# A change to a kernel

A Trainium2 kernel in raw Bass. Each change is traced through the code before it is run; then its result is given, and at the end why.

## The reference

~~~python
import numpy as np
import jax
import jax.numpy as jnp
def _softmax(x, axis=-1):
    return jax.nn.softmax(x, axis=axis)
def _gelu(x):
    return jax.nn.gelu(x, approximate=True)
def _silu(x):
    return jax.nn.silu(x)
def _sigmoid(x):
    return jax.nn.sigmoid(x)
def _layernorm(x, axis=-1, eps=1e-05):
    m = jnp.mean(x, axis=axis, keepdims=True)
    v = jnp.var(x, axis=axis, keepdims=True)
    return (x - m) / jnp.sqrt(v + eps)
def _scatter_add(tgt, idx, src, axis=0):
    return tgt.at[idx].add(src)
def _segment_sum(src, seg, n):
    return jax.ops.segment_sum(src, seg, n)
kernel_name = 'mk_recurrent_d1_jaxref_r8_f1a464'
def setup_inputs(seed: int=0):
    np.random.seed(seed)
    _w = jnp.asarray
    def _L0_attn_setup():
        import jax, jax.numpy as jnp
        import numpy as np
        HIDDEN = 256
        HEADS = 16
        HEAD_DIM = HIDDEN // HEADS
        NEG = -10000000000.0
        key = jax.random.key(seed)
        k1, k2, k3 = jax.random.split(key, 3)
        x = jax.random.normal(k1, (2, 256, HIDDEN), dtype=jnp.float32)
        w_qkv = jax.random.normal(k2, (HIDDEN, 3 * HIDDEN), dtype=jnp.float32) / np.sqrt(HIDDEN)
        w_out = jax.random.normal(k3, (HIDDEN, HIDDEN), dtype=jnp.float32) / np.sqrt(HIDDEN)
        return {'x': x, 'w_qkv': w_qkv, 'w_out': w_out}
    _L0_attn_in = _L0_attn_setup()
    def _L0_ffn_setup():
        import jax, jax.numpy as jnp
        import numpy as np
        N_BLOCKS = 6
        DIM = 256
        HIDDEN = 4 * DIM
        LN_EPS = 1e-05
        W_SCALE = 0.02
        def _block(x, w1, b1, w2, b2):
            h = jax.nn.gelu(jnp.einsum('bsd,hd->bsh', x, w1) + b1, approximate=False)
            return jnp.einsum('bsh,dh->bsd', h, w2) + b2 + x
        def _layernorm(x, g, b):
            mu = jnp.mean(x, axis=-1, keepdims=True)
            var = jnp.mean(jnp.square(x - mu), axis=-1, keepdims=True)
            return (x - mu) * jax.lax.rsqrt(var + LN_EPS) * g + b
        key = jax.random.key(seed)
        ks = jax.random.split(key, 4)
        x = jax.random.normal(ks[0], (4, 256, DIM), dtype=jnp.float32)
        W1 = jax.random.normal(ks[1], (N_BLOCKS, HIDDEN, DIM), dtype=jnp.float32) * W_SCALE
        B1 = jnp.zeros((N_BLOCKS, HIDDEN), dtype=jnp.float32)
        W2 = jax.random.normal(ks[2], (N_BLOCKS, DIM, HIDDEN), dtype=jnp.float32) * W_SCALE
        B2 = jnp.zeros((N_BLOCKS, DIM), dtype=jnp.float32)
        LN_G = jnp.ones((N_BLOCKS - 1, DIM), dtype=jnp.float32)
        LN_B = jnp.zeros((N_BLOCKS - 1, DIM), dtype=jnp.float32)
        return {'x': x, 'W1': W1, 'B1': B1, 'W2': W2, 'B2': B2, 'LN_G': LN_G, 'LN_B': LN_B}
    _L0_ffn_in = _L0_ffn_setup()
    _d = {'L0_attn_x': _L0_attn_in['x'], 'L0_attn_w_qkv': _L0_attn_in['w_qkv'], 'L0_attn_w_out': _L0_attn_in['w_out'], 'L0_ffn_W1': _L0_ffn_in['W1'], 'L0_ffn_B1': _L0_ffn_in['B1'], 'L0_ffn_W2': _L0_ffn_in['W2'], 'L0_ffn_B2': _L0_ffn_in['B2'], 'L0_ffn_LN_G': _L0_ffn_in['LN_G'], 'L0_ffn_LN_B': _L0_ffn_in['LN_B']}
    _x0 = _d['L0_attn_x']
    _d['L0_attn_x'] = jax.random.normal(jax.random.fold_in(jax.random.key(seed), 1), (4, 1024, 256), dtype=_x0.dtype)
    del _x0
    return _d
def reference(L0_attn_x, L0_attn_w_qkv, L0_attn_w_out, L0_ffn_W1, L0_ffn_B1, L0_ffn_W2, L0_ffn_B2, L0_ffn_LN_G, L0_ffn_LN_B):
    def _L0_attn_ref(x, w_qkv, w_out):
        import jax, jax.numpy as jnp
        import numpy as np
        HIDDEN = 256
        HEADS = 16
        HEAD_DIM = HIDDEN // HEADS
        NEG = -10000000000.0
        b, s, _ = x.shape
        qkv = x @ w_qkv
        qkv = qkv.reshape(b, s, 3, HEADS, HEAD_DIM)
        q, k, v = (qkv[:, :, 0], qkv[:, :, 1], qkv[:, :, 2])
        scale = jnp.sqrt(jnp.float32(HEAD_DIM)).astype(x.dtype)
        q = q / scale
        scores = jnp.einsum('bqhd,bkhd->bhqk', q, k)
        causal_mask = jnp.arange(s)[:, None] >= jnp.arange(s)[None, :]
        scores = jnp.where(causal_mask[None, None], scores, NEG)
        attn = jax.nn.softmax(scores, axis=-1)
        out = jnp.einsum('bhqk,bkhd->bqhd', attn, v).reshape(b, s, HIDDEN)
        return out @ w_out
    def _L0_ffn_ref(x, W1, B1, W2, B2, LN_G, LN_B):
        import jax, jax.numpy as jnp
        import numpy as np
        N_BLOCKS = 6
        DIM = 256
        HIDDEN = 4 * DIM
        LN_EPS = 1e-05
        W_SCALE = 0.02
        def _block(x, w1, b1, w2, b2):
            h = jax.nn.gelu(jnp.einsum('bsd,hd->bsh', x, w1) + b1, approximate=False)
            return jnp.einsum('bsh,dh->bsd', h, w2) + b2 + x
        def _layernorm(x, g, b):
            mu = jnp.mean(x, axis=-1, keepdims=True)
            var = jnp.mean(jnp.square(x - mu), axis=-1, keepdims=True)
            return (x - mu) * jax.lax.rsqrt(var + LN_EPS) * g + b
        for i in range(N_BLOCKS):
            x = _block(x, W1[i], B1[i], W2[i], B2[i])
            if i < N_BLOCKS - 1:
                x = _layernorm(x, LN_G[i], LN_B[i])
        return x
    x = L0_attn_x
    xn = _layernorm(x, axis=-1)
    s = _L0_attn_ref(xn, L0_attn_w_qkv, L0_attn_w_out)
    g = _silu(_L0_ffn_ref(xn, L0_ffn_W1, L0_ffn_B1, L0_ffn_W2, L0_ffn_B2, L0_ffn_LN_G, L0_ffn_LN_B))
    x = x + s * g
    return x
_drawn_inputs = setup_inputs
def setup_inputs(seed=0):
    import zlib
    import numpy as np
    out = dict(_drawn_inputs(seed))
    spreads = {'L0_ffn_B1': (0.0, 0.8),
     'L0_ffn_B2': (0.0, 0.363),
     'L0_ffn_LN_G': (1.0, 0.568),
     'L0_ffn_LN_B': (0.0, 0.443)}
    factors = {}
    for name, (base, spread) in spreads.items():
        noise = np.random.default_rng([zlib.crc32(name.encode()), seed]).standard_normal(out[name].shape)
        drawn = base * np.exp(spread * noise) if base else spread * noise
        out[name] = jnp.asarray(drawn.astype(out[name].dtype))
    for name, factor in factors.items():
        out[name] = (out[name] * factor).astype(out[name].dtype)
    return out
~~~

## The kernel

This version passes the check below. Parts that the changes do not touch are left out, as marked.

~~~python
from contextlib import ExitStack
import concourse.bass as bass
from concourse import mybir
F32 = mybir.dt.float32
F32R = mybir.dt.float32r
BF16 = mybir.dt.bfloat16
ALU = mybir.AluOpType
ACT = mybir.ActivationFunctionType
AX_X = mybir.AxisListType.X
P = 128
BATCH, SEQ, DIM = 4, 1024, 256
TOK = BATCH * SEQ
HEADS, HD = 16, 16
HALVES = DIM // P
GT = 512
TILES = GT // P
GROUPS = TOK // GT
PAIRS = GROUPS // 2
BLOCKS = 6
HID = 4 * DIM
CH = HID // P
EPS = 1e-5
HG = 4
QT = SEQ // P
BANK = 512
PARTS = 2
STACK = 3 * HD
ROWS = STACK + PARTS
# ... lines 29 to 38 stand in the diff
        self.nc, self.ctx = nc, ctx
    def sb(self, name, shape, dt=F32):
        return self.ctx.enter_context(self.nc.sbuf_tensor(name, shape, dt))
    def ps(self, name, shape, dt=F32):
        return self.ctx.enter_context(self.nc.psum_tensor(name, shape, dt))
    def sem(self, name):
        return self.ctx.enter_context(self.nc.semaphore(name))
def max_pieces():
    pieces = []
    for qt in range(QT):
        for half in range(1 + qt // HG):
            keys = min(P * (qt + 1) - BANK * half, BANK)
            columns = min(BANK // keys, PAIR)
            pieces += [(qt, half, c, columns, keys) for c in range(0, PAIR, columns)]
    return pieces
PIECES = max_pieces()
NP = len(PIECES)
TURN_AFTER = 4
STORES = 2 * PARTS * 16
def lay_out_stacks(sp, scratch, ones, n, laid):
    bt, hg = divmod(n, HG)
    for to, src, order in ((scratch["sq"], scratch["q"], (0, 0, 1)), (scratch["sk"], scratch["k"], (0, 1, 0))):
        for side in range(2):
            first = HG * HD * hg + PAIR * HD * side
            for r, part in enumerate(order):
                rows = src[first:first + PAIR * HD, part, SEQ * bt:SEQ * (bt + 1)].rearrange("(c d) n -> d c n", d=HD)
                sp.dma_start(to[n, SIDE * side + r * HD:SIDE * side + (r + 1) * HD, :, :], rows).then_inc(laid, 16)
    for side in range(2):
        to = scratch["sk"][n, SIDE * side + STACK:SIDE * side + ROWS, :, :].rearrange("a c (t q) -> a (c t) q", q=P)
        sp.dma_start(to, ones[:].broadcast_to([PARTS, PAIR * QT, P])).then_inc(laid, 16)
LAYING = 2 * 2 * 3 + 2
def load_stacks(sp, scratch, to_q, to_k, n, loaded):
    for to, src in ((to_q, scratch["sq"]), (to_k, scratch["sk"])):
# ... lines 72 to 77 stand in the diff
    sp.dma_start(keep["vb"][(AHEAD + bt) % 2], scratch["v"][bt]).then_inc(keep["v_loaded"][bt % 2], 16)
def augment(nc, pool, keep, n):
    bt, hg = divmod(n, HG)
    pool.wait_ge(keep["v_loaded"][bt % 2], 16 * (bt // 2 + 1))
    values = keep["vb"][(AHEAD + bt) % 2][:, :, HG * HD * hg:HG * HD * (hg + 1)].rearrange("p t (h d) -> p t h d", d=HD)
    nc.gpsimd.tensor_copy(keep["va"][n % 2][:, :, :, 0:HD], values).then_inc(keep["v_ready"], 1)
class MaxSearch:
    def __init__(s, nc, b, scratch, keep):
        s.nc, s.scratch = nc, scratch
# ... lines 87 to 93 left out
        s.loaded = [b.sem(f"x_loaded{u}") for u in range(2)]
        s.done, s.maxed = b.sem("x_done"), b.sem("x_maxed")
        s.chain, s.nm_ready, s.stored = b.sem("x_chain"), b.sem("x_nm_ready"), b.sem("x_stored")
        s.visits = []
        for m in range(N_GROUPS):
            for p in range(NP):
                s.visits.append((m, p))
                if m and p == TURN_AFTER:
                    s.visits.append((m - 1, NP))
        s.visits.append((N_GROUPS - 1, NP))
        s.at = {visit: i for i, visit in enumerate(s.visits)}
    def of_side(s, m, side):
        return s.apart[m % 2] if side and m < AHEAD else s.q[m % 2]
# ... lines 107 to 112 stand in the diff
            sp.dma_start(s.k[m % 2][rows, :, :].bitcast(F32), s.scratch["sk"][m, rows, :, :]).then_inc(s.loaded[m % 2], 16)
    def store(s, sp, m):
        sp.wait_ge(s.maxed, 2 * s.at[m, NP] + 2)
        for part in range(PARTS):
            for side in range(2):
                first = part * HG * QT + side * PAIR * QT
                row = SIDE * side + STACK + part
                to = s.scratch["sq"][m, row:row + 1, :, :].rearrange("a c (t q) -> a (c t) q", q=P)
                sp.dma_start(to, s.nmt[first:first + PAIR * QT, :]).then_inc(s.stored, 16)
    def pe_visit(s, pe, s_ps, v, whole):
        m, p = s.visits[v]
        if p == NP:
            pe.wait_ge(s.nm_ready, m + 1)
            pe.wait_ge(s.maxed, 2 * v)
# ... lines 127 to 133 stand in the diff
                if c == 0 and v:
                    pe.wait_ge(s.maxed, 2 * v - 1 + side)
                rows = slice(0, P) if whole else slice(SIDE * side, SIDE * side + STACK)
                i = s.nc.tensor.matmul(s_ps[:, side, c * keys:(c + 1) * keys], s.of_side(m, side)[rows, first + c, qt * P:(qt + 1) * P],
                                       s.k[m % 2][rows, first + c, half * BANK:half * BANK + keys], start=True, stop=True)
        i.then_inc(s.done, 1)
    def dve_visit(s, dve, s_ps, v):
        m, p = s.visits[v]
        dve.wait_ge(s.done, v + 1)
        if p == NP:
            if m:
                dve.wait_ge(s.stored, STORES * m)
            s.nc.vector.tensor_copy(s.nmt[:], s_ps[0:PARTS * HG * QT, 0, 0:P]).then_inc(s.maxed, 2)
            return
        qt, half, first, columns, keys = PIECES[p]
        mx = s.mx[m % 2]
        if qt // HG != half:
            s.nc.vector.reduce_max(mx[:, half, first::PAIR, qt], s_ps[:, :, 0:keys], AX_X).then_inc(s.maxed, 2)
# ... lines 152 to 160 left out
    def dve_negate(s, dve, m, step):
        mx, nc = s.mx[m % 2], s.nc
        flat = mx[:, 0, :, :].rearrange("p h t -> p (h t)")
        if step == 0:
            dve.wait_ge(s.maxed, 2 * s.at[m, NP - 1] + 2)
            nc.vector.tensor_tensor(mx[:, 0, :, QT // 2:QT], mx[:, 0, :, QT // 2:QT], mx[:, 1, :, QT // 2:QT], ALU.max).then_inc(s.chain, 1)
        elif step == 1:
            dve.wait_ge(s.chain, 2 * m + 1)
            nc.vector.tensor_scalar(s.nm[:, 0, :].bitcast(F32R), flat, -1.0, None, ALU.mult).then_inc(s.chain, 1)
        else:
            dve.wait_ge(s.chain, 2 * m + 2)
            nc.vector.scalar_tensor_tensor(s.nm[:, 1, :].bitcast(F32R), flat, -1.0, s.nm[:, 0, :], ALU.mult, ALU.subtract).then_inc(s.nm_ready, 1)
def weight_piece(sp, keep, w1t, w2t, i, g, loaded):
    w1v = w1t.rearrange("i (c p) h -> i p c h", p=P)
    sp.dma_start(keep["raw1"][g % 2], w1v[i][:, :, P * g:P * (g + 1)]).then_inc(loaded[g % 2], 16)
    sp.dma_start(keep["raw2"][g % 2], w2t[i, P * g:P * (g + 1), :]).then_inc(loaded[g % 2], 16)
def split_piece(nc, dve, keep, par, g, high, high_count):
# ... lines 178 to 181 left out
    nc.vector.tensor_copy(w2h[:, g, :], raw2).then_inc(high, 1)
    dve.wait_ge(high, high_count)
# ... lines 184 to 188 left out
def store_part(sp, scratch, keep, g, m):
    rows = scratch["q" if m < 2 else "k"][P * (m % 2):P * (m % 2) + P]
    sp.dma_start(rows[:, :, GT * g:GT * (g + 1)], part_tile(keep, g % 2, m).bitcast(F32)).then_inc(keep["part_stored"][g % 2][m], 16)
def project(nc, x, wqkv, w1t, w2t, scratch, keep):
    xres, ident = keep["xres"], keep["ident"]
    with ExitStack() as ctx:
# ... lines 195 to 199 left out
        part = [[part_tile(keep, u, m) for m in range(4)] for u in range(2)]
# ... lines 201 to 208 left out
        w_loaded, w_high, w_split = b.sem("p_w_loaded"), b.sem("p_w_high"), b.sem("p_w_split")
        x_loaded = [b.sem(f"p_x_loaded{g}") for g in range(GROUPS)]
        stats_done, mean_done, var_ready = b.sem("p_stats_done"), b.sem("p_mean_done"), b.sem("p_var_ready")
        rstd_ready, normed = b.sem("p_rstd_ready"), b.sem("p_normed")
        transposed, high_done, low_done = b.sem("p_transposed"), b.sem("p_high_done"), b.sem("p_low_done")
        qk_done, part0_done, part1_done = b.sem("p_qk_done"), b.sem("p_part0_done"), b.sem("p_part1_done")
        part_stored = keep["part_stored"]
        v_stored = [b.sem(f"p_v_stored{u}") for u in range(2)]
        v_done, v_copied = b.sem("p_v_done"), b.sem("p_v_copied")
        ident_ready, half_ready = b.sem("p_ident_ready"), b.sem("p_half_ready")
        piece_loaded = [b.sem(f"p_piece_loaded{u}") for u in range(2)]
        piece_high, piece_split = b.sem("p_piece_high"), b.sem("p_piece_split")
        block = ctx.enter_context(nc.Block())
        @block.sync
        def _(sp):
            xg = x.rearrange("(g j p) d -> g p j d", p=P, j=TILES)
            def load_x(g):
                sp.dma_start(xres[:, TILES * g:TILES * (g + 1), :], xg[g]).then_inc(x_loaded[g], 16)
# ... lines 227 to 233 left out
            def store_values(g):
                first = TILES * (g % 2)
# ... lines 236 to 268 left out
        def _(dve):
# ... lines 270 to 288 left out
            def low(g):
                dve.wait_ge(high_done, g + 1)
                if g >= 2:
                    dve.wait_ge(v_done, g - 1)
                nc.vector.tensor_tensor(gtl[g % 2][:], tr_ps[:], gth[g % 2][:].bitcast(F32), ALU.subtract).then_inc(low_done, 1)
            def split_low(g, m):
                to = part[g % 2][m]
# ... lines 296 to 320 left out
        def _(act):
            def high(g):
                act.wait_ge(transposed, g + 1)
                if g >= 2:
                    act.wait_ge(v_done, g - 1)
                nc.scalar.activation(gth[g % 2][:], tr_ps[:], ACT.Copy).then_inc(high_done, 1)
            def part0(g, m):
# ... lines 328 to 330 left out
                nc.scalar.activation(part[g % 2][m][:, 0, :], qk_ps[m][:], ACT.Copy,
                                     scale=0.25 if m < 2 else 1.0).then_inc(part0_done, 1)
# ... lines 333 to 345 left out
        def _(pe):
# ... lines 347 to 357 left out
            for g in range(GROUPS):
# ... lines 359 to 374 left out
                for j in range(TILES):
                    for c in range(HALVES):
                        for t, w in ((gth, wh), (gth, wl), (gtl, wh)):
                            first = c == 0 and t is gth and w is wh
# ... lines 379 to 382 left out
def mlp(nc, w1t, w2t, b1, b2, ln_g, ln_b, scratch, keep, search):
    xres, ident = keep["xres"], keep["ident"]
    sq, sk = stack_views(keep["sq"]), stack_views(keep["sk"])
# ... lines 386 to 388 left out
    LAST = GROUPS * (BLOCKS - 1)
    NORMED = LAST
    with ExitStack() as ctx:
# ... lines 392 to 408 left out
        s_ps = b.ps("m_s_ps", [P, 2, BANK])
# ... lines 410 to 419 left out
        tanh_done, gated = b.sem("m_tanh_done"), b.sem("m_gated")
# ... lines 421 to 502 left out
        def _(act):
            act.preload_act_table(ACT.Gelu)
            def high(t):
                act.wait_ge(transposed, t + 1)
                nc.scalar.activation(xth[t % 2][:], tr_ps[:], ACT.Copy).then_inc(xth_done, 1)
# ... lines 508 to 533 left out
        def _(dve):
# ... lines 535 to 541 left out
            def epilogue(t, k):
# ... lines 543 to 549 left out
                        nc.vector.scalar_tensor_tensor(xx, keep["tanh"], 1.0, xx, ALU.add, ALU.mult).then_inc(gated, 1)
# ... lines 551 to 561 left out
                elif k == 4:
                    dve.wait_ge(mean_done, t + 1)
                    nc.vector.tensor_scalar(var[:], mv[:, :, 1], EPS, None, ALU.add).then_inc(var_ready, 1)
# ... lines 565 to 579 left out
            for n in range(CHUNKS):
# ... lines 581 to 585 left out
                nc.vector.tensor_tensor(hidl[n % 4][:], hid[n % 2][:], hidh[n % 4][:].bitcast(F32), ALU.subtract).then_inc(low_done, 1)
# ... lines 587 to 645 left out
def attention_steps():
    def part(kt, col=0):
        half = kt // HG
# ... lines 649 to 653 left out
STEPS = attention_steps()
NS = len(STEPS)
FOURS = 3
NU = 2 * NS
LAST_STEP = [FOURS, NS - 1]
DIAGONALS = [[col for half, kt, lo, _, col in parts if P * kt == lo] for parts in STEPS]
SELECTS = sum(len(d) for d in DIAGONALS)
LAST_KEYS = (2, 7)
BUFS = 3
LATE = 2
# ... lines 664 to 687 stand in the diff
    AT = {}
    for v in VISITS:
        AT.setdefault((NS * (N_GROUPS - 2) - 2) * (v - VISITS[0]) // len(VISITS), []).append(v)
    with ExitStack() as ctx:
        b = Bufs(nc, ctx)
# ... lines 693 to 743 stand in the diff
                n, step = divmod(at, NS)
                for v in AT.get(at - 1, ()):
                    m, p = search.visits[v]
                    if p == NP:
# ... lines 748 to 775 stand in the diff
                    if i == 0:
                        pool.wait_ge(exp_done, NU * n + 2 * step + 2)
                    diag = prob[at % BUFS][:, :, col:col + P]
                    nc.gpsimd.affine_select(out=diag, in_=diag, compare_op=ALU.is_ge, fill=0.0, base=0,
                                            pattern=[[0, HG], [1, P]], channel_multiplier=-1).then_inc(masked, 1)
# ... lines 781 to 797 stand in the diff
            for at in range(ALL):
                n, step = divmod(at, NS)
                for u in range(2):
                    act.wait_ge(st_done, NU * n + 2 * step + u + 1)
                    if u == 0 and at >= BUFS:
                        act.wait_ge(av_done, at - BUFS + 1)
                    by_side = prob[at % BUFS][:].rearrange("p (s c) n -> p s c n", s=2)
                    if step == FOURS:
                        to, scores = by_side[:, :, :, BANK // 2 * u:BANK // 2 * (u + 1)], st_ps[u][:].rearrange("p s (c n) -> p s c n", c=PAIR)
                    else:
# ... lines 808 to 841 stand in the diff
                    if v == VISITS[-2]:
                        for step in range(3):
                            search.dve_negate(dve, N_GROUPS - 1, step)
                for half in range(2):
# ... lines 846 to 853 stand in the diff
                    dve.wait_ge(wo_loaded, 16)
                    nc.vector.tensor_copy(woh[:], wo_raw[:]).then_inc(wo_high, 1)
                if at == GATE_AT + 1:
                    dve.wait_ge(wo_high, 1)
                    nc.vector.tensor_tensor(wol[:], wo_raw[:], woh[:].bitcast(F32), ALU.subtract).then_inc(wo_split, 1)
# ... lines 859 to 871 stand in the diff
                for _, kt, lo, hi, col in STEPS[step][u:u + 1] if four else STEPS[step]:
                    for c in range(PAIR) if four else (u,):
                        for side in range(2):
                            rows = slice(SIDE * side, SIDE * side + ROWS)
                            first = BANK // 2 * c if four else col
                            i = nc.tensor.matmul(st_ps[u][:, side, first:first + hi - lo], ks[n % 2][rows, c, kt * P:(kt + 1) * P],
                                                 qs[n % 2][rows, c, lo:hi], start=True, stop=True)
                i.then_inc(st_done, 1)
            def values(at):
                n, step = divmod(at, NS)
                if DIAGONALS[step]:
                    pe.wait_ge(masked, SELECTS * n + sum(len(d) for d in DIAGONALS[:step + 1]))
                else:
                    pe.wait_ge(exp_done, NU * n + 2 * step + 2)
                if step == 0:
                    pe.wait_ge(keep["v_ready"], n + 1)
                for half, kt, lo, hi, col in STEPS[step]:
                    if kt == 0 and n:
                        pe.wait_ge(o_copied, 2 * n + half - 1)
                    last = LAST_KEYS[half]
                    for j in range(HG):
                        i = nc.tensor.matmul(o_ps[half][2 * HD * j:2 * HD * (j + 1), lo - BANK * half:hi - BANK * half], va[n % 2][:, kt, j, :],
                                             prob[at % BUFS][:, j, col:col + hi - lo], start=(kt == 0), stop=(kt == last), skip_group_check=True)
# ... lines 895 to 902 stand in the diff
                if i >= 2:
                    pe.wait_ge(mixed, i - 1)
                for c in range(HALVES):
                    for t, w in ((onh, woh), (onh, wol), (onl, woh)):
                        m = nc.tensor.matmul(s_ps[:, i % 2, 0:DIM], t[half][:, c, P * j:P * (j + 1)], w[:, c, :],
                                             start=(c == 0 and t is onh and w is woh), stop=(c == HALVES - 1 and t is onl))
                m.then_inc(proj_done, 1)
            seen, projected = VISITS[0], 0
            for at in range(END):
                n, step = divmod(at, NS)
# ... lines 913 to 915 left out
                for v in visits[0:1]:
                    if projected:
                        pe.wait_ge(mixed, projected)
# ... lines 919 to 926 left out
                for i in TILES_AT.get(at, ()):
                    project_tile(i, seen)
                    projected = i + 1
def gated_block(nc, x, wqkv, wout, w1t, b1, w2t, b2, ln_g, ln_b, out):
    scratch = {
        "q": nc.dram_tensor("q_parts", [DIM, PARTS, TOK], F32, kind="Internal").ap(),
        "k": nc.dram_tensor("k_parts", [DIM, PARTS, TOK], F32, kind="Internal").ap(),
# ... lines 934 to 939 stand in the diff
        apart = [b.sb(f"apart{u}", [P, PAIR * SEQ], F32R) for u in range(2)]
        shared = [b.sb(f"shared{n}", [P, HALVES * HID], F32R) for n in range(4)]
        keep = {
            "ident": b.sb("ident", [P, P]), "mhalf": b.sb("mhalf", [P, TILES]), "causal": b.sb("causal", [P, BANK]),
            "ones": b.sb("ones", [PARTS, 1, P]),
            "sq": shared[0:2], "sk": shared[2:4],
            "mq": [b.sb(f"mq{u}", [P, PAIR * SEQ], F32R) for u in range(2)],
            "mk": [b.sb(f"mk{u}", [P, PAIR * SEQ], F32R) for u in range(2)],
            "vb": [v[:].rearrange("p (t n) -> p t n", n=DIM).bitcast(F32) for v in apart],
            "va": [b.sb(f"va{u}", [P, QT, HG, 2 * HD]) for u in range(2)],
            "xres": b.sb("xres", [P, TOK // P, DIM]),
            "qk_loaded": [b.sem(f"qk_loaded{u}") for u in range(2)], "ones_loaded": b.sem("ones_loaded"),
            "v_loaded": [b.sem(f"v_loaded{u}") for u in range(2)], "laid": b.sem("laid"), "v_ready": b.sem("v_ready"),
            "part_stored": [[b.sem(f"part_stored{u}{m}") for m in range(4)] for u in range(2)],
        }
# ... lines 955 to 995 left out
~~~

## The check

Each version is built for the chip and then run in the instruction-level simulator with its race detector on. The run must end, and the outputs must be finite and agree with the reference within bounds. A version can fail by a data race, a semaphore race, a deadlock, NaN or inf, wrong values, a read of memory that it has not written, or a refusal by the build. The simulator fills memory that was never written with NaN and refuses most reads of bytes that still belong to an earlier tile.

## Change 1, to the kernel above

~~~diff
--- before.py
+++ after.py
@@ -29,10 +29,11 @@
 SIDE = P // 2
 PAIR = 2
 N_GROUPS = BATCH * HG
-AHEAD = 9
+AHEAD = 10
 LOADS = 4
-MOVES = 2 * HG
-TILE_BUFS = 4
+RELOADS = 3
+FLAT = 2 * HG * SEQ // P
+PAIR_BUFS = 3
 NEG = -1.0e30
 class Bufs:
     def __init__(self, nc, ctx):
@@ -72,6 +73,12 @@
         for side in range(2):
             rows = slice(SIDE * side, SIDE * side + ROWS)
             sp.dma_start(to[rows, :, :].bitcast(F32), src[n, rows, :, :]).then_inc(loaded, 16)
+def reload_k(sp, scratch, to_k, n, loaded):
+    rows = slice(0, SIDE + STACK)
+    sp.dma_start(to_k[rows, :, :].bitcast(F32), scratch["sk"][n, rows, :, :]).then_inc(loaded, 16)
+def reload_q(sp, scratch, to_q, n, loaded):
+    for rows in (slice(0, SIDE + STACK), slice(SIDE + STACK, SIDE + ROWS)):
+        sp.dma_start(to_q[rows, :, :].bitcast(F32), scratch["sq"][n, rows, :, :]).then_inc(loaded, 16)
 def stack_views(tensors):
     return [t[:].rearrange("p (c n) -> p c n", n=SEQ) for t in tensors]
 def load_values(sp, scratch, keep, bt):
@@ -107,6 +114,11 @@
     def load(s, sp, m):
         if m >= 2:
             sp.wait_ge(s.done, s.at[m - 2, NP - 1] + 1)
+        if m >= AHEAD:
+            rows = slice(0, SIDE + STACK)
+            sp.dma_start(s.q[m % 2][rows, :, :].bitcast(F32), s.scratch["sq"][m, rows, :, :]).then_inc(s.loaded[m % 2], 16)
+            sp.dma_start(s.k[m % 2][rows, :, :].bitcast(F32), s.scratch["sk"][m, rows, :, :]).then_inc(s.loaded[m % 2], 16)
+            return
         for side in range(2):
             rows = slice(SIDE * side, SIDE * side + STACK)
             sp.dma_start(s.of_side(m, side)[rows, :, :].bitcast(F32), s.scratch["sq"][m, rows, :, :]).then_inc(s.loaded[m % 2], 16)
@@ -127,7 +139,7 @@
             s.nc.tensor.transpose(s_ps[0:PARTS * HG * QT, 0, 0:P], s.nm[:].rearrange("p a m -> p (a m)"), s.ident[:]).then_inc(s.done, 1)
             return
         if p == 0:
-            pe.wait_ge(s.loaded[m % 2], LOADS * 16 * (m // 2 + 1))
+            pe.wait_ge(s.loaded[m % 2], 16 * sum(LOADS if i < AHEAD else 2 for i in range(m % 2, m + 1, 2)))
         qt, half, first, columns, keys = PIECES[p]
         for c in range(columns):
             for side in range(2):
@@ -664,24 +676,36 @@
 ALL = NS * N_GROUPS
 N_TILES = TOK // P
 GATE_AT = 2 * NS
-def part_copied_at(n, half):
+PAIR_DELAYS = {"gather": 4, "invert": 8, "keep": 9, "spread": 11,
+               ("divide", 0): 15, ("high", 0): 15, ("low", 0): 17, ("divide", 1): 18, ("high", 1): 18, ("low", 1): 20}
+NEAR_DELAYS = {"gather": 3, "invert": 5, "keep": 6, "spread": 7,
+               ("divide", 0): 10, ("high", 0): 10, ("low", 0): 11, ("divide", 1): 11, ("high", 1): 11, ("low", 1): 13}
+def copied_at(n, half):
     return NS * n + LAST_STEP[half] + LATE
-def part_schedule():
-    moves, stages, tiles = {}, {}, {}
-    for n in range(N_GROUPS):
-        last = n == N_GROUPS - 1
-        for half in range(2):
-            at = part_copied_at(n, half)
-            moves.setdefault(at + 1, []).append((n, half))
-            if n % 2:
-                for stage, delay in enumerate((2, 2, 3) if last else (4, 5, 7)):
-                    stages.setdefault(at + delay, []).append((n, half, stage))
-            if n % HG == HG - 1:
+def output_schedule():
+    stages, tiles = {}, {}
+    for n in range(N_GROUPS - 1):
+        at = copied_at(n, 1)
+        stages.setdefault(at + 1, []).append((n, "store"))
+        if n % 2:
+            for stage, delay in (NEAR_DELAYS if n == N_GROUPS - 3 else PAIR_DELAYS).items():
+                stages.setdefault(at + delay, []).append((n, stage))
+        if n % HG == HG - 1:
+            for half in range(2):
                 for j in range(TILES):
-                    tiles.setdefault(at + (4 + j if last else 8 + 3 * half + 2 * j), []).append(QT * (n // HG) + TILES * half + j)
-    return moves, stages, tiles
-MOVES_AT, STAGES_AT, TILES_AT = part_schedule()
-END = max(TILES_AT) + 4
+                    tiles.setdefault(at + 19 + 8 * half + 2 * j, []).append(QT * (n // HG) + TILES * half + j)
+    for half in range(2):
+        at = copied_at(N_GROUPS - 1, half)
+        stages.setdefault(at + 1, []).append((N_GROUPS - 1, ("store", half)))
+        stages.setdefault(at + 2, []).append((N_GROUPS - 1, ("load", half)))
+        for j in range(TILES):
+            tiles.setdefault(at + (6 if half == 0 else 5) + j, []).append(N_TILES - QT + TILES * half + j)
+    return stages, tiles
+STAGES_AT, TILES_AT = output_schedule()
+NORMED = N_GROUPS - 2
+LAST_HALF_AT = copied_at(N_GROUPS - 1, 0) + 4
+LAST_CHUNK_AT = copied_at(N_GROUPS - 1, 1) + 3
+END = max(TILES_AT) + 5
 def attend(nc, x, wout, out, scratch, keep, search):
     xres = keep["xres"]
     VISITS = range(search.at[AHEAD, 0], len(search.visits))
@@ -693,51 +717,79 @@
         qs, ks = stack_views(keep["sq"]), stack_views(keep["sk"])
         va = keep["va"]
         prob = [b.sb(f"a_prob{u}", [P, HG, BANK]) for u in range(BUFS)]
-        oout = [b.sb(f"a_oout{half}", [P, BANK]) for half in range(2)]
-        num = [b.sb(f"a_num{half}", [P, BANK]) for half in range(2)]
-        den = [b.sb(f"a_den{half}", [P, BANK]) for half in range(2)]
+        oout = [b.sb(f"a_oout{u}", [P, SEQ]) for u in range(2)]
+        num = [b.sb(f"a_num{u}", [P, SEQ]) for u in range(2)]
+        flat, den = b.sb("a_flat", [P, FLAT]), b.sb("a_den", [P, SEQ])
         onh = [b.sb(f"a_onh{half}", [P, HALVES, BANK], F32R) for half in range(2)]
         onl = [b.sb(f"a_onl{half}", [P, HALVES, BANK], F32R) for half in range(2)]
         wo_raw = b.sb("a_wo_raw", [P, HALVES, DIM])
         woh, wol = b.sb("a_woh", [P, HALVES, DIM], F32R), b.sb("a_wol", [P, HALVES, DIM], F32R)
-        xt = [b.sb(f"a_xt{c}", [P, DIM]) for c in range(TILE_BUFS)]
-        res = [b.sb(f"a_res{c}", [P, DIM]) for c in range(TILE_BUFS)]
-        tanh = b.sb("a_tanh", [P, TILES, DIM])
+        xt = [b.sb(f"a_xt{c}", [P, 2, DIM]) for c in range(PAIR_BUFS)]
+        res = [b.sb(f"a_res{c}", [P, 2, DIM]) for c in range(PAIR_BUFS)]
+        tanh = den[:].rearrange("p (t n) -> p t n", n=DIM)
         st_ps = [b.ps(f"a_st_ps{u}", [P, 2, BANK]) for u in range(2)]
         s_ps = b.ps("a_s_ps", [P, 2, BANK])
         o_ps = [b.ps(f"a_o_ps{u}", [P, BANK]) for u in range(2)]
         st_done, exp_done, masked, av_done = b.sem("a_st_done"), b.sem("a_exp_done"), b.sem("a_masked"), b.sem("a_av_done")
         o_copied = b.sem("a_o_copied")
-        moved = [b.sem(f"a_moved{half}") for half in range(2)]
+        o_stored = [b.sem(f"a_o_stored{u}") for u in range(2)]
+        num_loaded, flat_loaded, inv_stored, inv_loaded = b.sem("a_num_loaded"), b.sem("a_flat_loaded"), b.sem("a_inv_stored"), b.sem("a_inv_loaded")
+        last_loaded, last_inverted, chunk_high = [b.sem(f"a_last_loaded{half}") for half in range(2)], b.sem("a_last_inverted"), b.sem("a_chunk_high")
         inverted, divided, high_done, normed = b.sem("a_inverted"), b.sem("a_divided"), b.sem("a_high_done"), b.sem("a_normed")
         wo_loaded, wo_high, wo_split = b.sem("a_wo_loaded"), b.sem("a_wo_high"), b.sem("a_wo_split")
         tanh_done, gated = b.sem("a_tanh_done"), b.sem("a_gated")
         proj_done, mixed, added = b.sem("a_proj_done"), b.sem("a_mixed"), b.sem("a_added")
-        x_loaded = [b.sem(f"a_x_loaded{c}") for c in range(TILE_BUFS)]
-        stored = [b.sem(f"a_stored{c}") for c in range(TILE_BUFS)]
+        x_loaded = [b.sem(f"a_x_loaded{c}") for c in range(PAIR_BUFS)]
+        stored = [b.sem(f"a_stored{c}") for c in range(PAIR_BUFS)]
         block = ctx.enter_context(nc.Block())
         @block.sync
         def _(sp):
-            def move(n, half):
-                sp.wait_ge(o_copied, 2 * n + half + 1)
-                if n and n % 2 == 0:
-                    sp.wait_ge(normed, n - 1 + half)
-                for j in range(HG):
-                    to = slice(HG * HD * (n % 2) + HD * j, HG * HD * (n % 2) + HD * (j + 1))
-                    for part, row in ((num, 2 * HD * j), (den, 2 * HD * j + HD)):
-                        sp.dma_start(part[half][to, :], oout[half][row:row + HD, :]).then_inc(moved[half], 16)
-            def load_x(i):
-                c = i % TILE_BUFS
-                if i >= TILE_BUFS:
-                    sp.wait_ge(added, i - TILE_BUFS + 1)
-                sp.dma_start(xt[c][:], x[P * i:P * (i + 1), :]).then_inc(x_loaded[c], 16)
-            def store(i):
-                c = i % TILE_BUFS
-                sp.wait_ge(added, i + 1)
-                sp.dma_start(out[P * i:P * (i + 1), :], res[c][:]).then_inc(stored[c], 16)
+            def rows_of(n, first, columns):
+                heads = scratch["o"][n - 1:n + 1, :, columns].rearrange("g (j r) n -> (g j) r n", r=2 * HD)
+                return heads[:, first:first + HD, :]
+            def store_outputs(n, columns):
+                sp.dma_start(scratch["o"][n, :, columns], oout[n % 2][:, columns]).then_inc(o_stored[n % 2], 16)
+            def gather(n):
+                pair = n // 2
+                for u in range(2):
+                    sp.wait_ge(o_stored[u], 16 * (pair + 1))
+                if pair:
+                    sp.wait_ge(inv_stored, 16 * pair)
+                sp.dma_start(flat[:], rows_of(n, HD, slice(0, SEQ))[:, 0, :].rearrange("h (c t) -> h c t", t=FLAT)).then_inc(flat_loaded, 16)
+                if pair >= 2:
+                    sp.wait_ge(normed, 2 * (pair - 1))
+                sp.dma_start(num[pair % 2][:], rows_of(n, 0, slice(0, SEQ))).then_inc(num_loaded, 16)
+            def keep_inverse(n):
+                sp.wait_ge(inverted, n // 2 + 1)
+                sp.dma_start(scratch["inv"][n // 2].rearrange("h (c t) -> (h c) t", t=FLAT), flat[:]).then_inc(inv_stored, 16)
+            def spread(n):
+                pair = n // 2
+                sp.wait_ge(inv_stored, 16 * (pair + 1))
+                if pair:
+                    sp.wait_ge(divided, 2 * pair)
+                else:
+                    sp.wait_ge(gated, 1)
+                sp.dma_start(den[:], scratch["inv"][pair].rearrange("h (o n) -> h o n", o=1).broadcast_to([2 * HG, HD, SEQ])).then_inc(inv_loaded, 16)
+            def load_last(half):
+                columns = slice(BANK * half, BANK * (half + 1))
+                sp.wait_ge(o_stored[0], 16 * (N_GROUPS // 2))
+                sp.wait_ge(o_stored[1], 16 * (N_GROUPS // 2 + half))
+                if half == 0:
+                    sp.wait_ge(normed, NORMED)
+                sp.dma_start(den[:, columns], rows_of(N_GROUPS - 1, HD, columns)).then_inc(last_loaded[half], 16)
+                sp.dma_start(num[1][:, columns], rows_of(N_GROUPS - 1, 0, columns)).then_inc(last_loaded[half], 16)
+            def load_x(p):
+                c = p % PAIR_BUFS
+                if p >= PAIR_BUFS:
+                    sp.wait_ge(added, 2 * (p - PAIR_BUFS) + 2)
+                sp.dma_start(xt[c][:], x[2 * P * p:2 * P * (p + 1), :].rearrange("(t p) d -> p t d", p=P)).then_inc(x_loaded[c], 16)
+            def store(p):
+                c = p % PAIR_BUFS
+                sp.wait_ge(added, 2 * p + 2)
+                sp.dma_start(out[2 * P * p:2 * P * (p + 1), :].rearrange("(t p) d -> p t d", p=P), res[c][:]).then_inc(stored[c], 16)
             sp.dma_start(wo_raw[:], wout.rearrange("(c p) n -> p c n", p=P)).then_inc(wo_loaded, 16)
-            for i in range(TILE_BUFS):
-                load_x(i)
+            for p in range(PAIR_BUFS):
+                load_x(p)
             load_values(sp, scratch, keep, 1)
             searched = []
             for at in range(END):
@@ -748,28 +800,51 @@
                         search.store(sp, m)
                     if p == NP - 1 and m + 2 < N_GROUPS:
                         searched.append(m + 2)
-                if step in (1, FOURS + 1, NS - 2) and searched:
+                if step in (FOURS, NS - 2) and searched:
                     search.load(sp, searched.pop(0))
-                if step == 0:
-                    if n and n + 1 < N_GROUPS:
+                if step in (0, 1) and n and n + 1 < N_GROUPS:
+                    loaded = keep["qk_loaded"][(n + 1) % 2]
+                    if step == 0:
                         sp.wait_ge(st_done, NU * n)
+                        reload_k(sp, scratch, ks[(n + 1) % 2], n + 1, loaded)
+                    else:
                         sp.wait_ge(search.stored, STORES * (n + 2))
-                        load_stacks(sp, scratch, qs[(n + 1) % 2], ks[(n + 1) % 2], n + 1, keep["qk_loaded"][(n + 1) % 2])
+                        reload_q(sp, scratch, qs[(n + 1) % 2], n + 1, loaded)
                 if step == 3 and n:
                     bt = n // HG + 1
                     if n % HG == 0 and 2 <= bt < BATCH:
                         sp.wait_ge(keep["v_ready"], n)
                         load_values(sp, scratch, keep, bt)
-                for n, half in MOVES_AT.get(at, ()):
-                    move(n, half)
-                for i in TILES_AT.get(at - 2, ()):
-                    store(i)
-                    if i + TILE_BUFS < N_TILES:
-                        load_x(i + TILE_BUFS)
-            for c in range(TILE_BUFS):
-                sp.wait_ge(stored[c], 16 * (N_TILES // TILE_BUFS))
+                for n, stage in STAGES_AT.get(at, ()):
+                    if stage == "store":
+                        sp.wait_ge(o_copied, 2 * n + 2)
+                        store_outputs(n, slice(0, SEQ))
+                    elif stage == "gather":
+                        gather(n)
+                    elif stage == "keep":
+                        keep_inverse(n)
+                    elif stage == "spread":
+                        spread(n)
+                    elif stage[0] == "store":
+                        sp.wait_ge(o_copied, 2 * n + stage[1] + 1)
+                        store_outputs(n, slice(BANK * stage[1], BANK * (stage[1] + 1)))
+                    elif stage[0] == "load":
+                        load_last(stage[1])
+                for i in TILES_AT.get(at - 3, ()):
+                    if i % 2:
+                        store(i // 2)
+                        if i // 2 + PAIR_BUFS < N_TILES // 2:
+                            load_x(i // 2 + PAIR_BUFS)
+            for c in range(PAIR_BUFS):
+                sp.wait_ge(stored[c], 16 * len(range(c, N_TILES // 2, PAIR_BUFS)))
         @block.gpsimd
         def _(pool):
+            def high(n, half):
+                columns = slice(BANK * half, BANK * (half + 1))
+                pool.wait_ge(divided, n // 2 * 2 + half + 1)
+                if n >= HG:
+                    pool.wait_ge(proj_done, QT * (n // HG - 1) + TILES * (half + 1))
+                nc.gpsimd.tensor_copy(onh[half][:, n % HG // 2, :], num[n // 2 % 2][:, columns]).then_inc(high_done, 1)
             for at in range(END):
                 n, step = divmod(at, NS)
                 for i, col in enumerate(DIAGONALS[step] if at < ALL else ()):
@@ -781,17 +856,16 @@
                 if step == 5 and n and n + 1 < N_GROUPS:
                     pool.wait_ge(av_done, NS * n)
                     augment(nc, pool, keep, n + 1)
-                for n, half, stage in STAGES_AT.get(at, ()):
-                    if stage == 1:
-                        pool.wait_ge(divided, n // 2 * 2 + half + 1)
-                        if n >= HG:
-                            pool.wait_ge(proj_done, QT * (n // HG - 1) + TILES * (half + 1))
-                        nc.gpsimd.tensor_copy(onh[half][:, n % HG // 2, :], num[half][:]).then_inc(high_done, 1)
+                for n, stage in STAGES_AT.get(at, ()):
+                    if stage[0] == "high":
+                        high(n, stage[1])
+                if at == LAST_HALF_AT:
+                    high(N_GROUPS - 1, 0)
                 for i in TILES_AT.get(at - 1, ()):
-                    c = i % TILE_BUFS
+                    c, t = i // 2 % PAIR_BUFS, i % 2
                     pool.wait_ge(mixed, i + 1)
-                    pool.wait_ge(x_loaded[c], 16 * (i // TILE_BUFS + 1))
-                    nc.gpsimd.tensor_tensor(res[c][:], res[c][:], xt[c][:], ALU.add).then_inc(added, 1)
+                    pool.wait_ge(x_loaded[c], 16 * (i // 2 // PAIR_BUFS + 1))
+                    nc.gpsimd.tensor_tensor(res[c][:, t, :], res[c][:, t, :], xt[c][:, t, :], ALU.add).then_inc(added, 1)
         @block.scalar
         def _(act):
             act.preload_act_table(ACT.Exp)
@@ -808,34 +882,49 @@
                         to, scores = by_side[:, :, u, :], st_ps[u][:]
                     nc.scalar.activation(to, scores, ACT.Exp).then_inc(exp_done, 1)
                 if at == GATE_AT:
-                    nc.scalar.activation(tanh[:], xres[:, N_TILES - TILES:N_TILES, :], ACT.Tanh, scale=0.5).then_inc(tanh_done, 1)
+                    nc.scalar.activation(tanh, xres[:, N_TILES - TILES:N_TILES, :], ACT.Tanh, scale=0.5).then_inc(tanh_done, 1)
+            act.wait_ge(proj_done, N_TILES - QT)
+            for c in range(TILES):
+                act.wait_ge(divided, NORMED + c + 2)
+                nc.scalar.activation(onh[1][:, 1, P * c:P * (c + 1)], num[1][:, BANK + P * c:BANK + P * (c + 1)], ACT.Copy).then_inc(chunk_high, 1)
         @block.vector
         def _(dve):
             def copy_o(n, half):
                 dve.wait_ge(av_done, NS * n + LAST_STEP[half] + 1)
-                if n:
-                    dve.wait_ge(moved[half], 16 * MOVES * n)
-                nc.vector.tensor_copy(oout[half][:], o_ps[half][:]).then_inc(o_copied, 1)
-            def normalise(n, half, stage):
-                count = n // 2 * 2 + half + 1
-                if stage == 0:
-                    dve.wait_ge(moved[half], 16 * MOVES * (n + 1))
-                    nc.vector.reciprocal(den[half][:], den[half][:]).then_inc(inverted, 1)
-                elif stage == 1:
-                    dve.wait_ge(inverted, count)
-                    nc.vector.tensor_tensor(num[half][:], num[half][:], den[half][:], ALU.mult).then_inc(divided, 1)
-                else:
-                    fh = n % HG // 2
-                    dve.wait_ge(high_done, count)
-                    nc.vector.tensor_tensor(onl[half][:, fh, :], num[half][:], onh[half][:, fh, :].bitcast(F32), ALU.subtract).then_inc(normed, 1)
+                if n >= 2:
+                    dve.wait_ge(o_stored[n % 2], 16 * (n // 2))
+                nc.vector.tensor_copy(oout[n % 2][:, BANK * half:BANK * (half + 1)], o_ps[half][:]).then_inc(o_copied, 1)
+            def invert(n):
+                dve.wait_ge(flat_loaded, 16 * (n // 2 + 1))
+                nc.vector.reciprocal(flat[:], flat[:]).then_inc(inverted, 1)
+            def divide(n, half):
+                columns = slice(BANK * half, BANK * (half + 1))
+                values = num[n // 2 % 2][:, columns]
+                dve.wait_ge(num_loaded, 16 * (n // 2 + 1))
+                dve.wait_ge(inv_loaded, 16 * (n // 2 + 1))
+                nc.vector.tensor_tensor(values, values, den[:, columns], ALU.mult).then_inc(divided, 1)
+            def low(n, half):
+                columns, fh = slice(BANK * half, BANK * (half + 1)), n % HG // 2
+                dve.wait_ge(high_done, n // 2 * 2 + half + 1)
+                nc.vector.tensor_tensor(onl[half][:, fh, :], num[n // 2 % 2][:, columns], onh[half][:, fh, :].bitcast(F32), ALU.subtract).then_inc(normed, 1)
+            def invert_last(half, columns, nth):
+                dve.wait_ge(last_loaded[half], 32)
+                nc.vector.reciprocal(den[:, columns], den[:, columns]).then_inc(last_inverted, 1)
+            def divide_last(columns, nth):
+                dve.wait_ge(last_inverted, nth)
+                nc.vector.tensor_tensor(num[1][:, columns], num[1][:, columns], den[:, columns], ALU.mult).then_inc(divided, 1)
+            def low_chunk(c):
+                dve.wait_ge(chunk_high, c + 1)
+                nc.vector.tensor_tensor(onl[1][:, 1, P * c:P * (c + 1)], num[1][:, BANK + P * c:BANK + P * (c + 1)],
+                                        onh[1][:, 1, P * c:P * (c + 1)].bitcast(F32), ALU.subtract).then_inc(normed, 1)
             def mix(i):
-                c = i % TILE_BUFS
+                c, t = i // 2 % PAIR_BUFS, i % 2
                 dve.wait_ge(proj_done, i + 1)
-                if i >= TILE_BUFS:
-                    dve.wait_ge(stored[c], 16 * (i // TILE_BUFS))
+                if i // 2 >= PAIR_BUFS:
+                    dve.wait_ge(stored[c], 16 * (i // 2 // PAIR_BUFS))
                 if i == N_TILES - TILES:
                     dve.wait_ge(gated, 1)
-                nc.vector.scalar_tensor_tensor(res[c][:], s_ps[:, i % 2, 0:DIM], 0.5, xres[:, i, :], ALU.mult, ALU.mult).then_inc(mixed, 1)
+                nc.vector.scalar_tensor_tensor(res[c][:, t, :], s_ps[:, i % 2, 0:DIM], 0.5, xres[:, i, :], ALU.mult, ALU.mult).then_inc(mixed, 1)
             for at in range(END):
                 for v in AT.get(at, ()):
                     search.dve_visit(dve, s_ps, v)
@@ -846,8 +935,25 @@
                     n, left = divmod(at - LATE - LAST_STEP[half], NS)
                     if left == 0 and 0 <= n < N_GROUPS:
                         copy_o(n, half)
-                for n, half, stage in STAGES_AT.get(at, ()):
-                    normalise(n, half, stage)
+                for n, stage in STAGES_AT.get(at, ()):
+                    if stage == "invert":
+                        invert(n)
+                    if stage[0] == "divide":
+                        divide(n, stage[1])
+                    if stage[0] == "low":
+                        low(n, stage[1])
+                if at == LAST_HALF_AT:
+                    invert_last(0, slice(0, BANK), 1)
+                    divide_last(slice(0, BANK), 1)
+                if at == LAST_HALF_AT + 1:
+                    low(N_GROUPS - 1, 0)
+                c = at - LAST_CHUNK_AT
+                if 0 <= c < TILES:
+                    invert_last(1, slice(BANK + P * c, BANK + P * (c + 1)), c + 2)
+                if 1 <= c <= TILES:
+                    low_chunk(c - 1)
+                if 0 <= c < TILES:
+                    divide_last(slice(BANK + P * c, BANK + P * (c + 1)), c + 2)
                 for i in TILES_AT.get(at, ()):
                     mix(i)
                 if at == GATE_AT:
@@ -859,13 +965,13 @@
                 if at == GATE_AT + 2:
                     last = xres[:, N_TILES - TILES:N_TILES, :]
                     dve.wait_ge(tanh_done, 1)
-                    nc.vector.scalar_tensor_tensor(last, tanh[:], 1.0, last, ALU.add, ALU.mult).then_inc(gated, 1)
+                    nc.vector.scalar_tensor_tensor(last, tanh, 1.0, last, ALU.add, ALU.mult).then_inc(gated, 1)
         @block.tensor
         def _(pe):
             def scores(n, step, u):
                 U = NU * n + 2 * step + u
                 if U == NU * n:
-                    pe.wait_ge(keep["qk_loaded"][n % 2], LOADS * 16 * (n // 2 + 1))
+                    pe.wait_ge(keep["qk_loaded"][n % 2], 16 * (LOADS + RELOADS * (n // 2)))
                 if U >= 2:
                     pe.wait_ge(exp_done, U - 1)
                 four = step == FOURS
@@ -895,8 +1001,8 @@
                 i.then_inc(av_done, 1)
             def project_tile(i, seen):
                 half, j = i % QT // TILES, i % TILES
-                if j == 0:
-                    pe.wait_ge(normed, HG * (i // QT) + HG - 1 + half)
+                if j == 0 or i >= N_TILES - TILES:
+                    pe.wait_ge(normed, HG * (i // QT) + HG - 1 + half + (j if i >= N_TILES - TILES else 0))
                 if i == 0:
                     pe.wait_ge(wo_split, 1)
                 pe.wait_ge(search.maxed, 2 * seen)
@@ -934,6 +1040,8 @@
         "v": nc.dram_tensor("values", [BATCH, P, QT, DIM], F32, kind="Internal").ap(),
         "sq": nc.dram_tensor("q_stacks", [N_GROUPS, P, PAIR, SEQ], F32, kind="Internal").ap(),
         "sk": nc.dram_tensor("k_stacks", [N_GROUPS, P, PAIR, SEQ], F32, kind="Internal").ap(),
+        "o": nc.dram_tensor("outputs", [N_GROUPS, P, SEQ], F32, kind="Internal").ap(),
+        "inv": nc.dram_tensor("inverses", [N_GROUPS // 2, 2 * HG, SEQ], F32, kind="Internal").ap(),
     }
     with ExitStack() as ctx:
         b = Bufs(nc, ctx)
~~~

### Trace

1. The diff, in order.
 - Constants: `AHEAD` 9→10, new `RELOADS = 3`, `FLAT` = 2·4·1024/128 = 64, `PAIR_BUFS = 3`.
 - `reload_k` and `reload_q`: 112-row DMAs, plus one of rows 112..113 for q.
 - `MaxSearch.load`: two 112-row DMAs for m >= 10. `pe_visit` gets a new `loaded` count.
 - `output_schedule` replaces the move schedule.
 - Buffers: `oout`, `num` and `den` become [128,1024], `flat` is added, `tanh` aliases `den`, `xt`/`res` hold tile pairs.
 - sp: outputs go through DRAM `o` and `inv`. Pool, ACT and DVE: gather, invert, spread, divide, high, low, and the last group in chunks.
 - PE: new `qk_loaded` and `normed` counts.
 - DRAM: `o` [16,128,1024] and `inv` [8,8,1024].

2. `AHEAD = 10`. `vb` index (10+bt)%2 puts batch 0 in apart[0] and batch 1 in apart[1]. Groups 8 and 9 are the last to use `apart`, and `load_values(…, 1)` runs in attend, after the visits below `at[AHEAD, 0]`. The mlp waits for batch 0 are left out.

3. Search loads. The count for m=10 is 16·(4·5+2)=352, for m=11 the same, for m=14 16·(20+6)=416. Each matches four DMAs per early group and two per late one.
 - NP is 20: pieces 1,1,2,2,3,3,4,4. VISITS has 6·20+7=127 entries, beginning (10,0..4), (9,NP).
 - Could two load steps per group starve PE? Visit (10,19) is index 20 and (12,0) is index 42, well over two groups apart. That closes.
 - (15,NP) is index 126, placed below 14·NS−2, and `reload_q` of group 15 runs at 14·NS+1. The store precedes it on sp.

4. Bytes of the 112-row read. `rows = slice(0, SIDE + STACK)` is rows 0..111 of `scratch["sq"][m]` and `scratch["sk"][m]`. Who writes rows 48..63?
 - `lay_out_stacks` writes rows 0..47 and 64..111, and for `sk` only also 48..49 and 112..113 (`SIDE * side + STACK` to `+ ROWS`). Its 12+2 DMAs are exactly `LAYING`.
 - `MaxSearch.store` writes `sq` rows 48, 49, 112, 113, after the maxima of group m.
 - So no printed line writes rows 50..63 of either tensor for any group. When `load` fetches m=10, `sq` rows 48 and 49 are unwritten as well, because their store waits on `maxed` for that same group.
 - The old loads used `SIDE * side` to `+ STACK` or `+ ROWS` and never touched this gap.
 - Does arithmetic consume it? Search matmuls not in `whole` mode take rows 0..47 and 64..111; scores take 0..49 and 64..113. The gap stays out of every printed sum, but the DMA itself reads unwritten DRAM into SBUF. Left-out lines may fill the tensors; none printed does.

5. Reload counts. Groups 0 and 1 bring 4 DMAs, later ones 1+2: 16·(4+3·(n//2)), 112 for n=2. Rows 112..113 of `ks` hold ones from the first load and stay. `st_done` NU·n covers the last readers of the slot.

6. Gather and inverse. `o[n-1:n+1]` split by r=32 gives 8 heads; 16 value rows give 128 partitions in the order the old moves used. `flat` is 8·16 rows of 64, `inv` returns in the same order, and the broadcast makes [8,16,1024] for `den`.
 - pair 0: `gather` waits 16 on both `o_stored`. `flat` is reused only after `inv_stored` 16·pair.
 - pair 2: `num[0]` waits `normed` 2, so both halves of pair 0 are finished.
 - `den` waits `divided` 2·pair, and for pair 0 `gated` 1, which ends the `tanh` alias.
 - `oout[n % 2]` waits 16·(n//2) stores. All close.

7. Does the near schedule block Pool? `high(13,1)` waits `proj_done` 24. `NS` is not printed in full; the widths pack into 9 steps at least. With 9, `copied_at(11,1)`=109, the last of those tiles is at 142, and the Pool wait falls at 127+11=138. Pool then issues no masks for steps after 138 until PE reaches 142. Steps 4 and 5 of group 15 would have to be free of diagonals; `attention_steps` and the PE loop are left out, so no cycle can be shown. Tile 23 itself needs `mixed` 22, met by the mix at 138.

8. Last group. `divided` reaches 14 after pair 6, 15 for half 0, 16..19 for chunks; ACT waits `NORMED + c + 2`=16+c. `normed` is 15 for tile 24 and 16+j for tiles 28..31, which equals 12+3+1+j. `last_inverted` counts 1 then c+2. `load_last(1)` waits 16·9 on `o_stored[1]`: seven full stores and two halves. ACT's `proj_done` 24 guards the reuse of `onh[1]`. These counts agree.

9. Tile pairs. `load_x(p)` waits `added` 2(p−3)+2, mix waits 16·(p//3) stores, and the final counts over 16 pairs are 6, 5, 5. They close.

10. Space. Kept tiles that are printed: 125,968 bytes. Attend: prob 24,576, oout and num 16,384, flat 256, den 4,096, onh and onl 16,384, wo 6,144, xt and res 12,288, in all 80,128. The sum is 206,096 against about 212,992 (the Trainium skill's SBUF page gives 208 KiB usable). The search tiles add a little over 5 KiB, so it should fit. New Pool operands are all SBUF, so the PSUM ban is respected.

11. Weighing. Synchronisation counts close wherever printed; the Pool wait in step 7 is only a possibility. The 112-row DMAs read DRAM rows that no printed line has written, on every schedule, first at `load` of group 10. The forecast is a refusal of that unwritten read, with some doubt, since no printed arithmetic uses those rows and an unseen line could fill them.

Verdict before the run: it reads memory that it has not written, or goes out of bounds (chance of passing: 42 in 100).

### Result

The version produced NaN or inf.

~~~text
NonfiniteError: q_stacks has 32768 nan elements, 14.285714285714285%
~~~

## Trying a fix

Step 4 found it. The message's 32768 is rows 48..63 times 2048, one seventh of a 112-row read, so `MaxSearch.load` fetched `sq`. `reload_k` and `reload_q` share the gap. The repair fills `sk`'s gap within existing DMAs and splits the `sq` reads by side.

~~~diff
--- before.py
+++ after.py
@@ -66,6 +66,6 @@
                 sp.dma_start(to[n, SIDE * side + r * HD:SIDE * side + (r + 1) * HD, :, :], rows).then_inc(laid, 16)
     for side in range(2):
-        to = scratch["sk"][n, SIDE * side + STACK:SIDE * side + ROWS, :, :].rearrange("a c (t q) -> a (c t) q", q=P)
-        sp.dma_start(to, ones[:].broadcast_to([PARTS, PAIR * QT, P])).then_inc(laid, 16)
+        to = scratch["sk"][n, SIDE * side + STACK:SIDE * (side + 1), :, :].rearrange("(a r) c (t q) -> a (r c t) q", a=PARTS, q=P)
+        sp.dma_start(to, ones[:].broadcast_to([PARTS, (SIDE - STACK) // PARTS * PAIR * QT, P])).then_inc(laid, 16)
 LAYING = 2 * 2 * 3 + 2
 def load_stacks(sp, scratch, to_q, to_k, n, loaded):
@@ -78,5 +78,5 @@
     sp.dma_start(to_k[rows, :, :].bitcast(F32), scratch["sk"][n, rows, :, :]).then_inc(loaded, 16)
 def reload_q(sp, scratch, to_q, n, loaded):
-    for rows in (slice(0, SIDE + STACK), slice(SIDE + STACK, SIDE + ROWS)):
+    for rows in (slice(0, ROWS), slice(SIDE, SIDE + ROWS)):
         sp.dma_start(to_q[rows, :, :].bitcast(F32), scratch["sq"][n, rows, :, :]).then_inc(loaded, 16)
 def stack_views(tensors):
@@ -117,5 +117,7 @@
         if m >= AHEAD:
             rows = slice(0, SIDE + STACK)
-            sp.dma_start(s.q[m % 2][rows, :, :].bitcast(F32), s.scratch["sq"][m, rows, :, :]).then_inc(s.loaded[m % 2], 16)
+            for first in (0, SIDE):
+                part = slice(first, first + STACK)
+                sp.dma_start(s.q[m % 2][part, :, :].bitcast(F32), s.scratch["sq"][m, part, :, :]).then_inc(s.loaded[m % 2], 16)
             sp.dma_start(s.k[m % 2][rows, :, :].bitcast(F32), s.scratch["sk"][m, rows, :, :]).then_inc(s.loaded[m % 2], 16)
             return
@@ -140,5 +142,5 @@
             return
         if p == 0:
-            pe.wait_ge(s.loaded[m % 2], 16 * sum(LOADS if i < AHEAD else 2 for i in range(m % 2, m + 1, 2)))
+            pe.wait_ge(s.loaded[m % 2], 16 * sum(LOADS if i < AHEAD else RELOADS for i in range(m % 2, m + 1, 2)))
         qt, half, first, columns, keys = PIECES[p]
         for c in range(columns):
~~~

The `sq` reads now touch only rows written beforehand, and the merged `sk` reads find ones in rows 48..63. `LAYING` stays 14 and each reload still brings three DMAs; a late search load now brings three, so group 10 waits for 368. The new risks are the merged `(r c t)` pattern and that count. The Pool wait of step 7, or another fault hidden so far, could still show, but a pass is more likely. Chance of passing: 73 in 100.

The patched version passed the check.

The run confirms that the NaN read is gone and that the patched waits end in the simulator; the patched version was not run on a chip. The patch cures the fault: `sq` reads skip unwritten rows, and merged `sk` reads meet defined ones. It gives up the merged q read, so a late search load takes three DMAs. Filling `sk` rows 114..127 serves no printed load. No run tested the `sk` hunk alone.

## Why change 1 failed

The rule comes from the check: memory that was never written is NaN, and a DMA that reads it fails even where no later sum uses those rows. Before the change, the printed loads of `sq` and `sk` stopped at `STACK` or `ROWS` on each side and so never read rows 50..63.

Harm on a chip is unlikely: `scores` uses rows 0..49 and 64..113, with `sq` rows 48 and 49 stored before `reload_q` reads them, and the split search uses 0..47 and 64..111. The calls that pass `whole` are left out, so this holds if it is false for groups from `AHEAD` on.

The trace in hindsight. Step 4 decided it: it named the reader, the rows and the missing writer, including `sq` rows 48 and 49.

Step 11 and the verdict found the right read but leaned to another class of failure: the check reported NaN in `q_stacks`.

Step 4 is too wide in "The gap stays out of every printed sum", and step 11 in "no printed arithmetic uses those rows": the printed `pe_visit` takes `slice(0, P)` when `whole` is set, which includes rows 48..63; its callers are left out.

Step 4 left open whether unseen lines fill the gap; the message shows that none did for `q_stacks` before that read. For `sk` rows 50..63 there is no report, but the patched version fills them.

Step 7 rested on left-out lines and a guessed `NS`. The patched version keeps that Pool wait unchanged, and its run ended, so no deadlock occurred in the simulator. Step 2 also rested on left-out mlp waits.

Step 1 is wrong to list gather and spread under Pool, ACT and DVE: `gather` and `spread` are functions of the `@block.sync` program, and `sp` issues their DMAs. The forecast did not rest on it.

To carry over. When several row-range DMAs are merged into one that spans a gap, list every writer of each row in the source tensor before the first such read, including rows whose store comes only after the reader's own work.
